# A change to a kernel

A Trainium2 kernel in Tile. Each change is traced through the code before it is run; then its result is given, and at the end why.

## The inputs

From the reference program:

~~~python
kernel_name = 'mk_gnn_resnorm_d1_gnn_r8_e7dcf2'
_drawn_inputs = setup_inputs
def setup_inputs(seed: int=0):
    np.random.seed(seed)
    _w = jnp.asarray
    def _rec_inputs():
        import jax
        import jax.numpy as jnp
        _gk = jax.random.key(seed)
        x = -0.0008691 + 1 * jax.random.normal(jax.random.fold_in(_gk, 1), (12500, 128), jnp.float32)
        src = jax.random.randint(jax.random.fold_in(_gk, 2), (400000,), 0, 12500, jnp.int32)
        dst = jax.random.randint(jax.random.fold_in(_gk, 3), (400000,), 0, 12500, jnp.int32)
        _o = jnp.argsort(dst, stable=True)
        src = src[_o]
        dst = dst[_o]
        edge_type_2 = jax.random.randint(jax.random.fold_in(_gk, 12), (400000,), 0, 2, jnp.int32)
        return (x, src, dst, edge_type_2)
    x, src, dst, edge_type_2 = _rec_inputs()
    def _L0_gnn_setup():
        import jax, jax.numpy as jnp
        import numpy as np
        IN_DIM = 128
        OUT_DIM = 128
        N_NODES = 1250
        N_EDGES = 80000
        key = jax.random.key(seed)
        ks = jax.random.split(key, 9)
        X = jax.random.normal(ks[0], (N_NODES, IN_DIM), dtype=jnp.float32)
        edge_index = jax.random.randint(ks[1], (2, N_EDGES), 0, N_NODES, dtype=jnp.int64)
        edge_types = jax.random.randint(ks[2], (N_EDGES,), 0, 2, dtype=jnp.int64)
        s = 1.0 / np.sqrt(IN_DIM)
        W_data = jax.random.uniform(ks[3], (OUT_DIM, IN_DIM), minval=-s, maxval=s, dtype=jnp.float32)
        b_data = jax.random.uniform(ks[4], (OUT_DIM,), minval=-s, maxval=s, dtype=jnp.float32)
        W_control = jax.random.uniform(ks[5], (OUT_DIM, IN_DIM), minval=-s, maxval=s, dtype=jnp.float32)
        b_control = jax.random.uniform(ks[6], (OUT_DIM,), minval=-s, maxval=s, dtype=jnp.float32)
        W_self = jax.random.uniform(ks[7], (OUT_DIM, IN_DIM), minval=-s, maxval=s, dtype=jnp.float32)
        b_self = jax.random.uniform(ks[8], (OUT_DIM,), minval=-s, maxval=s, dtype=jnp.float32)
        return {'X': X, 'edge_index': edge_index, 'edge_types': edge_types, 'W_data': W_data, 'b_data': b_data, 'W_control': W_control, 'b_control': b_control, 'W_self': W_self, 'b_self': b_self}
    _L0_gnn_all = _L0_gnn_setup()
    _L0_gnn_in = {k: v for k, v in _L0_gnn_all.items() if k in ('W_data', 'b_data', 'W_control', 'b_control', 'W_self', 'b_self')}
    del _L0_gnn_all
    return {'x': x, 'src': src, 'dst': dst, 'edge_type_2': edge_type_2, 'L0_gnn_W_data': _L0_gnn_in['W_data'], 'L0_gnn_b_data': _L0_gnn_in['b_data'], 'L0_gnn_W_control': _L0_gnn_in['W_control'], 'L0_gnn_b_control': _L0_gnn_in['b_control'], 'L0_gnn_W_self': _L0_gnn_in['W_self'], 'L0_gnn_b_self': _L0_gnn_in['b_self']}
def setup_inputs(seed=0):
    import zlib
    import numpy as np
    out = dict(_drawn_inputs(seed))
    spreads = {}
    factors = {'L0_gnn_b_self': 3.344}
    for name, (base, spread) in spreads.items():
        noise = np.random.default_rng([zlib.crc32(name.encode()), seed]).standard_normal(out[name].shape)
        drawn = base * np.exp(spread * noise) if base else spread * noise
        out[name] = jnp.asarray(drawn.astype(out[name].dtype))
    for name, factor in factors.items():
        out[name] = (out[name] * factor).astype(out[name].dtype)
    return out
~~~

## The kernel

This version passes the check below. Parts that the changes do not touch are left out, as marked.

~~~python
from contextlib import ExitStack
import concourse.bass as bass
import concourse.tile as tile
from concourse import mybir
from concourse._compat import with_exitstack
from concourse.masks import make_identity
FP = mybir.dt.float32
BF = mybir.dt.bfloat16
I32 = mybir.dt.int32
AF = mybir.ActivationFunctionType
OP = mybir.AluOpType
AX = mybir.AxisListType
PSUM = bass.MemoryType.PSUM
DRAM = bass.MemoryType.DRAM
P = 128
D = 128
N = 12500
E = 400000
NC = E // P
GC = 125
NG = NC // GC
GN = P * GC * N // E
PB = 5
PL = 25
EC = 20
CQ = EC // 4
NE = 5
NWIN = 2 * NE
LAG = 2
DPC = P * N // E
PAD = 10
PW = DPC + 2 * PAD
EW = 88
AW = PW + DPC * (PL - 1)
WMAX = max(AW, EW)
M0 = 50
R = 640
CAP = 32
NBLK = -(-N // P)
NQ = 25
NCELL = 4 * NQ
OVF = 64
TOP = 7
HOLD = 18
AHEAD = 14
ACC_ROWS = 99 * P
EPS = 1e-5
# ... lines 48 to 63 left out
):
    nc = tc.nc
    const = ctx.enter_context(tc.tile_pool(name="const", bufs=1))
    ident = const.tile([P, P], FP, name="ident")
    make_identity(nc, ident)
    eps = const.tile([P, 1], FP, name="eps")
    nc.vector.memset(eps, EPS)
    wT = const.tile([P, 3, D], FP, name="wT")
    brow = const.tile([1, 3, D], FP, name="brow")
    bad = const.tile([1, 1], I32, name="bad")
# ... lines 74 to 80 left out
def finish_rows(nc, fp, h, rows, k, eps, dest):
    st = fp.tile([P, 2, 6], FP, name="st")
    mv = fp.tile([P, 2, 2], FP, name="mv")
# ... lines 84 to 86 left out
    sd = fp.tile([P, 2], FP, name="sd")
    nc.scalar.activation(sd[:rows, :k], mv[:rows, :k, 1], AF.Sqrt, bias=eps[:rows])
    rs = fp.tile([P, 2], FP, name="rs")
    nc.vector.reciprocal(rs[:rows, :k], sd[:rows, :k])
    nm = fp.tile([P, 2], FP, name="nm")
    nc.vector.scalar_tensor_tensor(nm[:rows, :k], mv[:rows, :k, 0], -1.0, rs[:rows, :k], op0=OP.mult, op1=OP.mult)
    o = fp.tile([P, 2, D], FP, name="o")
# ... lines 94 to 98 left out
def merged(*streams):
    for _, _, u in sorted(((at, k, u) for k, us in enumerate(streams) for at, u in us), key=lambda t: t[:2]):
        u()
def evenly(units, a=0.0, b=1.0):
    return [(a + (b - a) * (k + 0.5) / len(units), u) for k, u in enumerate(units)]
def short_path(ctx, tc, const, ident, eps, wT, brow, bad, x, src, dst, etype, ws, bs, out):
    nc = tc.nc
    keep = ctx.enter_context(tc.tile_pool(name="keep", bufs=1))
    dram = ctx.enter_context(tc.tile_pool(name="dram", bufs=1, space=DRAM))
    scr = ctx.enter_context(tc.tile_pool(name="scr", bufs=3, space=DRAM))
    ld = ctx.enter_context(tc.tile_pool(name="ld", bufs=2))
    pre = ctx.enter_context(tc.tile_pool(name="pre", bufs=2))
    big = ctx.enter_context(tc.tile_pool(name="big", bufs=1))
    two = ctx.enter_context(tc.tile_pool(name="two", bufs=2))
    ps1 = ctx.enter_context(tc.tile_pool(name="ps1", bufs=1, space=PSUM))
    ps2 = ctx.enter_context(tc.tile_pool(name="ps2", bufs=3, space=PSUM))
    psg = ctx.enter_context(tc.tile_pool(name="psg", bufs=2, space=PSUM))
    def side():
        return ps1.tile([P, 512], FP, name="side")
    def windows(g):
        c = g * GC
        for i in range(NE):
            yield "p", i, c, PB
            yield "e", i, c + PB, EC
            c += PB + EC
    def of_p(g, i):
        return PL if g % 2 and i == NE - 1 else PB
    def edges(a, c, n):
        return a[c * P:(c + n) * P].rearrange("(p c) -> p c", c=n)
# ... lines 128 to 132 left out
    def load(g, kind):
        names = ("src", "dst", "typ")
        if kind == "e":
            raw[kind, g] = [ld.tile([P, NE, EC], I32, name=f"e{name}") for name in names]
# ... lines 137 to 141 left out
        else:
            raw[kind, g] = [ld.tile([rows_p, P], I32, name=f"p{name}") for name in names]
# ... lines 144 to 150 left out
    first_i = {k: keep.tile([1, NG, NE], I32, name=f"first_{k}") for k in "ep"}
    def load_first(kind):
        for k, i, c, _ in windows(0):
            if k == kind:
                nc.sync.dma_start(
                    out=first_i[k][:, :, i:i + 1],
                    in_=dst.rearrange("(o g e) -> o g e", o=1, g=NG)[:, :, c * P:c * P + 1],
                )
# ... lines 159 to 161 left out
    near_i = keep.tile([rows_p, NG], I32, name="near_i")
    for kind, i, c, _ in windows(0):
# ... lines 164 to 172 left out
    x3 = keep.tile([P, NBLK, 3, D], BF, name="x3")
    rows3 = dram.tile([N, 3 * D], BF, name="rows3")
    step = 14
    def split_x(pool):
        tiles, units = {}, []
        pieces = [(b, min(step, NBLK - b), P) for b in range(0, NBLK, step)]
        b, m, _ = pieces.pop()
        pieces += [(b, m - 1, P), (b + m - 1, 1, N - (NBLK - 1) * P)]
        def at(t, b, m, rows):
            return t[b * P:b * P + (m - 1) * P + rows, :].rearrange("(k p) d -> p k d", p=rows)
        def fetch(b, m, rows):
            t = tiles[b] = pool.tile([P, step, D], FP, name="xt")[:rows, :m, :]
            nc.scalar.dma_start(out=t, in_=at(x, b, m, rows))
        def split(b, m, rows):
            t = tiles.pop(b)
            h, mm, lo = (x3[:rows, b:b + m, j, :] for j in range(3))
            nc.scalar.copy(h, t)
            nc.vector.tensor_sub(t, t, h)
            nc.scalar.copy(mm, t)
            parted.append(nc.vector.tensor_sub(lo, t, mm))
        def store():
            for b, m, rows in pieces:
                nc.sync.dma_start(
                    out=at(rows3, b, m, rows), in_=x3[:rows, b:b + m].rearrange("p k j d -> p k (j d)")
                )
# ... lines 198 to 201 left out
            def unit(k=k, p=p):
                split(*p)
                if k + ahead < len(pieces):
                    fetch(*pieces[k + ahead])
            units.append(unit)
        return units, store
    split_units, store_rows = split_x(pro.enter_context(tc.tile_pool(name="pro", bufs=4)))
    tmp = early.enter_context(tc.tile_pool(name="tmp", bufs=1))
    wn = tmp.tile([P, 3, D], FP, name="wn")
    bias = keep.tile([P, 2, D], BF, name="bias")
# ... lines 212 to 215 left out
    def iota(shape, pattern, base, mult, name):
        t = tmp.tile([P] + shape, I32, name=name)
        nc.gpsimd.iota(t, pattern=pattern, base=base, channel_multiplier=mult)
        return t
    def table(n, base, name):
        t = keep.tile([P, n], BF, name=name)
        nc.vector.tensor_copy(t, iota([n], [[1, n]], base, 0, f"{name}_i"))
        return t
    cell_col = keep.tile([P, NCELL], BF, name="cell_col")
# ... lines 225 to 230 left out
    ident_b = keep.tile([P, P], BF, name="ident_b")
    nc.vector.tensor_copy(ident_b, ident)
    lane_f = keep.tile([P, 1], FP, name="lane_f")
    nc.vector.tensor_copy(lane_f, iota([1], [[0, 1]], 0, 1, "i3"))
    zero = keep.tile([P, 1], FP, name="zero")
    nc.vector.memset(zero, 0.0)
    start1 = keep.tile([P, 1], FP, name="start1")
# ... lines 238 to 240 left out
    left = keep.tile([P, 1], FP, name="left")
# ... lines 242 to 246 left out
    blks = [keep.tile([P, NE, 2 * EC], BF, name=f"blk{k}") for k in range(3)]
    for t in blks:
        nc.vector.memset(t, -1.0)
    slot_col = keep.tile([P, TOP, OVF], BF, name="slot_col")
    nc.vector.tensor_copy(slot_col, iota([TOP, OVF], [[-1, TOP], [1, OVF]], 0, 0, "i5"))
    om_all = keep.tile([P, TOP + 1, OVF], BF, name="om_all")
    nc.vector.memset(om_all, 0.0)
    ltri = keep.tile([P, 4, P], BF, name="ltri")
    free, own = iota([4, P], [[P // 4, 4], [1, P]], 0, 0, "i6"), iota([4], [[P // 4, 4]], 0, 1, "i7")
    own_f = tmp.tile([P, 4], FP, name="own_f")
# ... lines 257 to 259 left out
    for a in range(4):
        nc.vector.tensor_scalar(ltri[:, a, :], free[:, a, :], own_f[:, a:a + 1], None, op0=OP.is_gt)
    one_col = keep.tile([P, P], BF, name="one_col")
    nc.vector.memset(one_col, 0.0)
    nc.vector.memset(one_col[:, 0:6], 1.0)
    scale = tmp.tile([1, 2, P], BF, name="scale")
    nc.vector.memset(scale[:, 0, :], 128.0)
    nc.vector.memset(scale[:, 1, :], 1.0)
    worst = keep.tile([P, 3, P], FP, name="worst")
    nc.vector.memset(worst, 0.0)
    over_n = keep.tile([P, len(each_e)], BF, name="over_n")
    halves = tmp.tile([1, 2, NG * NE], I32, name="halves")
# ... lines 272 to 275 left out
    halves_b = tmp.tile([1, 2, NG * NE], BF, name="halves_b")
    nc.vector.tensor_copy(halves_b, halves)
    fin0 = side()
    for i in range(2):
        nc.tensor.matmul(fin0[:, :NG * NE], scale[:, i, :], halves_b[:, i, :], start=(i == 0), stop=(i == 1))
    node0 = keep.tile([P, NG, NE], FP, name="node0")
    nc.vector.tensor_copy(node0, fin0[:, :NG * NE].rearrange("p (g w) -> p g w", w=NE))
    def places_after(ins):
        with tc.issue_after(ins.ins):
            places_and_weights()
    def places_and_weights():
        near = raw["near"] = keep.tile([rows_p, NG], FP, name="near")
        from_i = tmp.tile([rows_p, 1], I32, name="from_i")
        from_f = tmp.tile([rows_p, 1], FP, name="from_f")
        nc.gpsimd.iota(from_i, pattern=[[0, 1]], base=-PAD, channel_multiplier=DPC)
        nc.vector.tensor_copy(from_f, from_i)
        for k in range(1, NE):
            ge = raw[f"ge{k}"] = tmp.tile([rows_p, 1], FP, name=f"ge{k}")
            nc.vector.tensor_scalar(
                ge, from_f, float(DPC * PB * k - PAD), float(-DPC * PB), op0=OP.is_ge, op1=OP.mult
            )
        for k in range(1, NE):
            nc.vector.tensor_add(from_f, from_f, raw.pop(f"ge{k}"))
        nc.vector.tensor_scalar(near, near_i, from_f, None, op0=OP.add)
        place = tmp.tile([1, 2, NG, NWIN], FP, name="place")
        ref = tmp.tile([1, NG, NE, 2], I32, name="ref")
        nc.gpsimd.iota(ref, pattern=[[GN, NG], [0, NE], [-PAD, 2]], base=PAD - M0, channel_multiplier=0)
        ref = ref.rearrange("o g e k -> o g (e k)")
        least = tmp.tile([1, NG, NWIN], FP, name="least")
        for i, (_, _, c, _) in enumerate(windows(0)):
            nc.vector.memset(least[:, :, i:i + 1], float(max(0, c * DPC - PAD)))
        for at, k in enumerate("pe"):
                each = place[:, 0].rearrange("o g (i k) -> o g i k", k=2)[:, :, :, at]
                nc.vector.tensor_tensor(
                    each, first_i[k], ref.rearrange("o g (i k) -> o g i k", k=2)[:, :, :, at], op=OP.subtract
                )
        nc.vector.tensor_tensor(place[:, 1], place[:, 0], least, op=OP.max)
        nc.vector.tensor_scalar(place[:, 1], place[:, 1], float(R - WMAX), None, op0=OP.min)
        place_i = raw["place"] = keep.tile([1, NG, NWIN], I32, name="place_i")
        nc.vector.tensor_copy(place_i, place[:, 1])
        nc.vector.tensor_tensor(place[:, 0], place[:, 0], place[:, 1], op=OP.not_equal)
        nc.vector.tensor_reduce(worst[0:1, 2, 0:1], place[:, 0].rearrange("o g w -> o (g w)"), AX.X, OP.max)
        wps = side()
        for i in range(3):
            nc.tensor.transpose(wps[:, i * D:(i + 1) * D], wn[:, i, :], ident)
        nc.scalar.copy(wT, wps[:, :3 * D].rearrange("p (i d) -> p i d", d=D))
    b_parts = dram.tile([3, 3, D], BF, name="b_parts")
    def bparts():
        part = tmp.tile([1, 3, 3, D], BF, name="part")
        rest = tmp.tile([1, 3, D], FP, name="rest")
        nc.vector.tensor_copy(part[:, 0], brow)
        nc.vector.tensor_tensor(rest, brow, part[:, 0], op=OP.subtract)
        nc.vector.tensor_copy(part[:, 1], rest)
        nc.vector.tensor_tensor(part[:, 2], rest, part[:, 1], op=OP.subtract)
        nc.sync.dma_start(
            out=b_parts.rearrange("j i d -> (j i d)").rearrange("(o e) -> o e", o=1),
            in_=part.rearrange("o j i d -> o (j i d)"),
        )
    def bias_rows():
        for at in [at + k for at in range(0, P, CAP) for k in (0, 3)]:
            nc.sync.dma_start(out=bias[at:at + 3, :, :], in_=b_parts[:, 0:2, :])
        nc.sync.dma_start(out=bias[6:9, 0, :], in_=b_parts[:, 2, :])
    codes = {}
    def code_of(rel, typ, width, k, kind):
        rows, n = rel.shape
        w = worst[:rows, k, :n]
        nc.vector.scalar_tensor_tensor(w, rel, float(1 - width), w, op0=OP.add, op1=OP.max)
        nc.vector.scalar_tensor_tensor(w, rel, -1.0, w, op0=OP.mult, op1=OP.max)
        second = pre.tile([rows, n], FP, name=f"{kind}sec")
        nc.vector.tensor_scalar(second, typ, 0.0, float(width), op0=OP.not_equal, op1=OP.mult)
        code = pre.tile([rows, n], FP, name=f"{kind}code")
        nc.vector.scalar_tensor_tensor(code, rel, 1.0 if kind == "e" else 0.0, second, op0=OP.add, op1=OP.add)
        return code
    def twice(name, t):
        t2 = pre.tile(list(t.shape) + [2], BF, name=name, bufs=3)
        nc.scalar.copy(t2, t.rearrange("p (n o) -> p n o", o=1).to_broadcast(list(t2.shape)))
        return t2
    def prep_p(g):
        s, d, t = raw.pop(("p", g))
        n = rows_p
        sf = pre.tile([n, P], FP, name="psf")
        rel = pre.tile([n, P], FP, name="prel")
        def first():
            nc.vector.tensor_copy(sf, s)
            nc.vector.tensor_scalar(rel, d, raw["near"][:, g:g + 1], None, op0=OP.subtract)
            codes["n", g] = code_of(rel, t, PW, 0, "p")
        def then():
            ps = side()
            nc.tensor.transpose(ps[:, :n], sf, ident[:n, :n])
            nc.tensor.transpose(ps[:, 128:128 + n], codes.pop(("n", g)), ident[:n, :n])
            idx = pre.tile([P, n], I32, name="pidx", bufs=3)
            nc.scalar.copy(idx, ps[:, :n])
            codes["p", g] = (idx, twice("pcol2", ps[:, 128:128 + n]))
        return [first, then]
    def prep_e(g):
        s, d, t = (a.rearrange("p i c -> p (i c)") for a in raw.pop(("e", g)))
        n = NE * EC
        rel = pre.tile([P, n], FP, name="erel")
        shape = [P, NE, EC]
        nc.vector.tensor_tensor(
            rel.rearrange("p (i c) -> p i c", c=EC), d.rearrange("p (i c) -> p i c", c=EC),
            node0[:, g].rearrange("p (i o) -> p i o", o=1).to_broadcast(shape), op=OP.subtract,
        )
        code = code_of(rel, t, EW, 1, "e")
        parts = pre.tile([P, 2, n], I32, name="parts")
# ... lines 381 to 384 left out
        pk = pre.tile([P, n], FP, name="pk")
        nc.vector.scalar_tensor_tensor(pk, s, 256.0, code, op0=OP.mult, op1=OP.add)
        vals2 = pre.tile([P, n, 2, 2], BF, name="vals2", bufs=3)
# ... lines 388 to 390 left out
    slots = {}
    def select(sel, col, code2):
        rows, n, width = sel.shape
        shape = [rows, n, width // 2, 2]
        nc.vector.tensor_tensor(
            sel.rearrange("p n (w t) -> p n w t", t=2),
            col[:rows].rearrange("p (o w t) -> p o w t", o=1, t=2).to_broadcast(shape),
            code2.rearrange("p n (o t) -> p n o t", o=1).to_broadcast(shape),
            op=OP.is_equal,
        )
        return sel
    def spare_slots(w, at):
        if w < 0:
            return [lambda: None] * 4
        s = slots[w]
        def over_before():
            nc.tensor.matmul(
                at["ahead"][:, 500:501], ltri[:, 0, :], over_n[:, w:w + 1], start=True, stop=True, skip_group_check=True
            )
        def over_matrix():
            s["om"] = om_all.rearrange("p k o -> p (k o)")
            nc.vector.tensor_scalar(om_all[:, :TOP], slot_col, at["ahead"][:, 500:501], None, op0=OP.is_equal)
        def turn():
            for k in range(TOP):
                nc.tensor.matmul(
                    at["rk"][:, 504:507], s["om"][:, k * OVF:k * OVF + P], s["bits"][:, :, k],
                    start=(k == 0), stop=(k == TOP - 1), skip_group_check=True,
                )
        def keep():
            code = s["code"][:OVF, NQ - 1:NQ]
            nc.scalar.copy(code, at["rk"][:OVF, 506:507].rearrange("p (n o) -> p n o", o=1).to_broadcast(list(code.shape)))
            part = two.tile([OVF, 2], FP, name="part")
            nc.scalar.copy(part, at["rk"][:OVF, 504:506])
            idx = two.tile([OVF, 1], I32, name="idx")
            nc.scalar.activation(idx, part[:, 0:1], AF.Identity, bias=part[:, 1:2], scale=128.0)
            s["idx"] = idx
        return [over_before, over_matrix, turn, keep]
    def give_slots(w):
        g, i = each_e[w]
# ... lines 430 to 432 left out
        def block_matrix():
            O = s["held"] = two.tile([P, EC * NCELL], BF, name="O")
            s["O"] = O.rearrange("p (c j) -> p c j", j=NCELL)
            select(s["O"], cell_col, blk2)
        def same_lane():
            eq = big.tile([P, EC, EC], BF, name="eq")
            shape = [P, EC, EC // 2, 2]
            run = bass.AP(tensor=blk.tensor, offset=blk.offset, ap=[blk.ap[0], [1, EC], [2, EC // 2], [1, 2]])
            nc.vector.tensor_tensor(
                eq.rearrange("p a (b t) -> p a b t", t=2),
                blk2.rearrange("p a (o t) -> p a o t", o=1).to_broadcast(shape),
                run,
                op=OP.is_equal,
            )
            s["eq"] = eq
        def fours():
            h = s["prod"] = big.tile([P, EC, NCELL], BF, name="prod")
            nc.vector.tensor_add(h[:, :2 * CQ], s["O"][:, :2 * CQ], s["O"][:, 2 * CQ:])
            nc.vector.tensor_add(h[:, 2 * CQ:3 * CQ], h[:, :CQ], h[:, CQ:2 * CQ])
        def before():
            s["ahead"] = side()
            cols = s["ahead"][:, :CQ * NCELL].rearrange("p (c j) -> p c j", j=NCELL)
            for a in range(4):
                cells = slice(a * NQ, (a + 1) * NQ)
                nc.tensor.matmul(
                    cols[:, :, cells], ltri[:, a, :], s["prod"][:, 2 * CQ:3 * CQ, cells],
                    start=(a == 0), stop=(a == 3), skip_group_check=True,
                )
            spares = s["spares"] = spare_slots(w - 1, s)
            spares[0]()
        def ranks():
            ahead = two.tile([P, NCELL], BF, name="ahead")
            with nc.allow_low_precision(reason="whole numbers; those over 256 need not be exact"):
                nc.vector.tensor_reduce(
                    ahead, s["ahead"][:, :CQ * NCELL].rearrange("p (c j) -> p j c", j=NCELL), AX.X, OP.add
                )
            prod = s["prod"]
# ... lines 470 to 473 left out
            half = big.tile([P, EC, h], BF, name="half")
# ... lines 475 to 477 left out
            found = two.tile([P, EC], FP, name="found")
            nc.vector.tensor_reduce(found, half[:, :, :26], AX.X, OP.add)
            rank = s["rank"] = two.tile([P, EC, 2], BF, name="rank")
            nc.vector.tensor_copy(rank, found.rearrange("p (c o) -> p c o", o=1).to_broadcast([P, EC, 2]))
        def over():
            key = two.tile([P, EC], FP, name="key")
            nc.vector.scalar_tensor_tensor(key, s["rank"][:, :, 0], CAP - 0.5, pk, op0=OP.is_ge, op1=OP.mult)
            top = two.tile([P, 8], FP, name="top")
            nc.vector.max(top, key)
            full = two.tile([P, 8], FP, name="full")
            nc.vector.tensor_scalar(full, top, 0.0, None, op0=OP.is_gt)
            with nc.allow_low_precision(reason="a whole number up to 8"):
                nc.vector.tensor_reduce(over_n[:, w:w + 1], full, AX.X, OP.add)
            top_i = two.tile([P, 8], I32, name="top_i")
            nc.vector.tensor_copy(top_i, top)
            bits = two.tile([P, 3, 8], I32, name="bits")
# ... lines 494 to 498 left out
            s["bits"] = two.tile([P, 3, 8], BF, name="bits_b")
            nc.scalar.copy(s["bits"], bits)
        def rank_matrix():
            rm = select(big.tile([P, EC, CAP], BF, name="rm"), rank_col, s["rank"])
            rv = s["rv"] = two.tile([P, EC, 2, CAP], BF, name="rv")
            shape = [P, EC, 2, CAP // 2, 2]
            nc.vector.tensor_tensor(
                rv.rearrange("p c v (r t) -> p c v r t", t=2),
                rm.rearrange("p c (o r t) -> p c o r t", o=1, t=2).to_broadcast(shape),
                vals2.rearrange("p c v (o t) -> p c v o t", o=1).to_broadcast(shape),
                op=OP.mult,
            )
        def put():
            s["rk"] = side()
            for c in range(EC):
                m = P if c < EC - 1 else NCELL
                nc.tensor.matmul(
                    s["rk"][:m, :2 * CAP], s["held"][:, c * NCELL:c * NCELL + m], s["rv"][:, c].rearrange("p v r -> p (v r)"),
                    start=(c == 0), stop=(c == EC - 1), skip_group_check=True,
                )
        def spread():
            cell = s["cell"] = two.tile([P, 2 * CAP], BF, name="cell")
            nc.scalar.copy(cell, s["rk"][:, :2 * CAP])
            there = scr.tile([NCELL, CAP], BF, name="there")
            nc.sync.dma_start(out=there[:, :], in_=cell[:NCELL, :CAP])
            pick = s["pick"] = two.tile([P, NCELL, CAP], BF, name="pick")
            nc.sync.dma_start(
                out=pick.rearrange("p j r -> p (j r)"),
                in_=there.rearrange("(o j) r -> o (j r)", o=1).to_broadcast([P, NCELL * CAP]),
            )
        def turn_codes():
            for a in range(4):
                nc.tensor.matmul(
                    s["rk"][CAP * a:CAP * (a + 1), 100:100 + NQ], s["cell"][:, CAP:], ident_b[:, a * NQ:(a + 1) * NQ],
                    start=True, stop=True, skip_group_check=True,
                )
        def keep_codes():
            s["spares"][2]()
            rk = s["rk"]
            code = s["code"] = two.tile([P, NQ, 2], BF, name="code")
            at = rk[:, 100:100 + NQ].rearrange("p (n o) -> p n o", o=1)
            nc.scalar.copy(code, at.to_broadcast(list(code.shape)))
            s["spares"][3]()
# ... lines 542 to 545 left out
    def pick_matrix(w):
        def half(a, b):
            t = slots[w]["pick"][:, a:b].rearrange("p j r -> p (j r)")
            nc.vector.tensor_scalar(t, t, lane_f, None, op0=OP.is_equal)
        return [(0.6, lambda: half(0, NCELL))]
    acc, added, parts_in = {}, [], {}
    def sums():
        return ps2.tile([P, 512], FP, name="sums")
    def cells_of(ps, width, k):
        return ps[:, k * 2 * width:(k + 1) * 2 * width]
    def add_rows(out, msg, sel, start, stop):
        for j in range(3):
            nc.tensor.matmul(
                out, msg[:, j * D:(j + 1) * D], sel, start=(start and j == 0), stop=stop, skip_group_check=True
            )
    lap = R - GN
    acc_start = dram.tile([P, 4, R], FP, name="acc_start")
    def begin_acc(g):
        if g not in acc:
            acc[g] = fp.tile([P, 4, R], FP, name="acc")
            if g > 1:
                nc.sync.dma_start(out=acc[g], in_=acc_start)
                return
            at = lap if g else 0
            for cells, start in (
                (acc[g][:, 0:2, :], zero), (acc[g][:, 2, at:], start1), (acc[g][:, 3, :], zero), (acc[g][:, 2, :at], zero)
            ):
                if cells.shape[-1]:
                    shape = list(cells.shape)
                    start = start.rearrange("p (o c) -> p o c", o=1) if len(shape) == 3 else start
                    nc.scalar.copy(cells, start.to_broadcast(shape))
            if g == 1:
                nc.sync.dma_start(out=acc_start, in_=acc[g])
    def pass_on(g):
        assert parts_in[g] == NWIN - g % 2
        if g + 1 < NG:
            begin_acc(g + 1)
            added.append(nc.vector.tensor_add(acc[g + 1][:, :, :lap], acc[g + 1][:, :, :lap], acc[g][:, :, GN:]))
    def accumulate(g, i, ps, wide, width):
        begin_acc(g)
        parts_in[g] = parts_in.get(g, 0) + 1
        with tc.issue_after(added[-2].ins) if len(added) > 1 else ExitStack():
            at = nc.vector.value_load(raw["place"][0:1, g, i:i + 1], min_val=0, max_val=R - WMAX)
        win = acc[g][:, :, bass.ds(at, width)]
        added.append(nc.vector.tensor_add(win, win, ps[:, :4 * wide].rearrange("p (a w) -> p a w", w=wide)[:, :, :width]))
    to_fetch = [(g, i, c) for g in range(NG) for i in range(NE) for c in range(of_p(g, i))]
    fetched, due, spare = [], [], []
    def fetch():
        g, i, c = to_fetch.pop(0)
        msg = mp.tile([P, 3 * D], BF, name="msg")
        at = i * PB + c
        fetched.append(msg)
        return nc.gpsimd.indirect_dma_start(
            out=msg, out_offset=None, in_=rows3[:, :],
            in_offset=bass.IndirectOffsetOnAxis(ap=codes["p", g][0][:, at:at + 1], axis=0),
        )
    def paced(now, gate):
        if spare:
            gather = spare.pop()()
        elif to_fetch and due[len(due) - len(to_fetch)] <= now:
            gather = fetch()
        else:
            return
        tc.add_manual_dep(
            gather.ins, gate.ins.name,
            mybir.DependencyInfo(mybir.DependencyClass.Sync, mybir.DependencyReason.DATA), reason="paced",
        )
    def gathered(g, i):
        n = of_p(g, i)
        s = {}
        def choose():
            sel = sp.tile([P, PL, 2 * PW], BF, name="psel")[:, :n]
            s["sel"] = select(sel, near_col, codes["p", g][1][:, i * PB:i * PB + n])
        def chunk(c):
# ... lines 620 to 627 left out
            add_rows(rows, s["msg"], sel, c == 0, c == n - 1)
            nc.tensor.matmul(cnt, one_col, sel, start=False, stop=(c == n - 1), skip_group_check=True)
            if c == n - 1:
                accumulate(g, 2 * i, s["ps"], AW, PW + DPC * (n - 1))
        return evenly([lambda c=c: chunk(c) for c in range(n)])
    def spare_rows(w):
        msg = slots[w]["last"] = two.tile([P, 3 * D], BF, name="last")
        return nc.gpsimd.indirect_dma_start(
            out=msg[:OVF, :], out_offset=None, in_=rows3[:, :],
            in_offset=bass.IndirectOffsetOnAxis(ap=slots[w]["idx"], axis=0),
        )
    def picked(w, tiled, ending, fin_used, before):
# ... lines 640 to 642 left out
        def choose(q0, n=8):
            sel = select(sp.tile([P, 9, 2 * EW], BF, name="esel")[:, :n], code_col, slots[w]["code"][:, q0:q0 + n])
            for k in range(n):
                s["sel"][q0 + k] = sel[:, k]
        def pick(ps, q, a0=0):
            for a in range(a0, 4):
                last = nc.tensor.matmul(
                    ps[CAP * a:CAP * (a + 1), :], slots[w]["pick"][:, a * NQ + q, :],
                    x3[:, 4 * q + a - a0].rearrange("p j d -> p (j d)"), start=True, stop=True, skip_group_check=True,
                )
            return last
        def rows(q):
            ps = psg.tile([P, pair, 512], FP, name="got")
            msg = two.tile([P, pair, 3 * D], BF, name="emsg", bufs=5)
            for k in range(pair):
                last = pick(ps[:, k, :3 * D], q + k)
                s["msg"][q + k] = msg[:, k, :]
            nc.scalar.copy(msg, ps[:, :, :3 * D])
            return last
        def last_rows():
            q = NQ - 1
            ps = psg.tile([P, pair, 512], FP, name="got")[:, 0] if fin_used else side()
            pick(ps[:, :3 * D], q, 2)
            nc.scalar.copy(s["msg"][q][OVF:, :], ps[OVF:, :3 * D])
        def count(q):
            if q == 0:
                s["ps"] = sums()
            nc.tensor.matmul(
                cells_of(s["ps"], EW, 1)[CAP * (q % 4):CAP * (q % 4 + 1), :], one_col[:, :CAP], s["sel"][q],
                start=(q < 4), stop=(q + 4 >= NQ), skip_group_check=True,
            )
        def add(q0, q1):
            for q in range(q0, q1):
                add_rows(cells_of(s["ps"], EW, 0), s["msg"].pop(q), s["sel"][q], False, q == NQ - 1)
        def unit(t):
            if t == 1 and w > 0:
                spare.append(lambda: spare_rows(w))
            for q in range(t * per, (t + 1) * per, pair):
# ... lines 681 to 690 left out
            if t == 2:
                assert not spare
                s["msg"][NQ - 1] = slots[w]["last"]
            if t == 3:
                choose(16, 9)
# ... lines 696 to 698 left out
            if t == turns - 2:
                last_rows()
            if t == 1 and before:
                before()
            if t > 0:
# ... lines 704 to 706 left out
        def end():
            early, *more = tiled.get(turns, [lambda: None])
            early()
            add((turns - 1) * per, NQ)
            for u in more:
                u()
            accumulate(g, 2 * i + 1, s["ps"], EW, EW)
        turns = (NQ - 1) // per
        return evenly([lambda t=t: unit(t) for t in range(turns)]), end
    soon = {NE - 2: (0, 1, 2), NE - 1: (3, 4)}
    assert (starts["p"][NE - 1]) * DPC - PAD >= 3 * (P - 3)
    def finish(g, ks):
        full = P - 3
        tiles = []
        for k in ks:
            a, b = min(k * full, GN), min(k * full + full, GN + M0)
            a = M0 if g == 0 and k == 0 else a
            tiles.append((g * GN - M0 + a, a, b - a))
        return finish_batch(g, tiles)
    def finish_batch(g, tiles):
        s = {}
        k = len(tiles)
        full = max(t[2] for t in tiles)
        def begin():
            s["xs"] = fp.tile([P, 4, D], FP, name="xs")
            for i, (_, _, rows) in enumerate(tiles):
                if rows < full:
                    nc.vector.memset(s["xs"][:, i, :], 1.0)
            for i, (n, _, rows) in enumerate(tiles):
                nc.sync.dma_start(out=s["xs"][:rows, i, :], in_=x[n:n + rows, :])
        def counts():
            a, b = tiles[0][1], tiles[-1][1] + tiles[-1][2]
            cnt = fp.tile([P, 2, 512], BF, name="cnt", bufs=1)
            s["cnt"] = cnt[:, :, :b - a]
            nc.scalar.copy(s["cnt"], acc[g][:, 2:4, a:b])
            nc.vector.scalar_tensor_tensor(
                s["cnt"], s["cnt"], left, acc[g][:, 2:4, a:b], op0=OP.mult, op1=OP.add
            )
        def turn():
            ps = side()
            s["xT"] = fp.tile([P, 512], FP, name="xT", bufs=1)
            for i, (_, _, rows) in enumerate(tiles):
                nc.tensor.transpose(ps[:, i * P:i * P + rows], s["xs"][:rows, i, :], ident[:rows, :rows])
            for i, (_, _, rows) in enumerate(tiles):
                nc.scalar.copy(s["xT"][:, i * P:i * P + rows], ps[:, i * P:i * P + rows])
        def product(i):
            if i == 0:
                s["ph"] = side()
            _, c, rows = tiles[i]
            terms = [(s["xT"][:, i * P:i * P + rows], wT[:, 2, :])]
            terms += [(acc[g][:, t, c:c + rows], wT[:, t, :]) for t in range(2)]
            at = c - tiles[0][1]
            terms += [(s["cnt"][:, t, at:at + rows], bias[:, t, :]) for t in range(2)]
            for j, (left, right) in enumerate(terms):
                nc.tensor.matmul(
                    s["ph"][:rows, i * D:(i + 1) * D], left, right, start=(j == 0), stop=(j == len(terms) - 1)
                )
        def norm():
            h = s["h"] = fp.tile([P, 4, D], FP, name="h")
            st = fp.tile([P, 4, 6], FP, name="st")
            mv = s["mv"] = fp.tile([P, 4, 2], FP, name="mv")
            for i, (_, _, rows) in enumerate(tiles):
                nc.vector.scalar_tensor_tensor(
                    h[:rows, i, :], s["ph"][:rows, i * D:(i + 1) * D], 0.0, s["xs"][:rows, i, :], op0=OP.max, op1=OP.add
                )
            for i, (_, _, rows) in enumerate(tiles):
                if rows < full:
                    nc.vector.memset(mv[:, i, :], 1.0)
                nc.vector.bn_stats(st[:rows, i, :], h[:rows, i, :])
                nc.vector.bn_aggr(mv[:rows, i, :], st[:rows, i, :])
        def write():
            h, mv = s["h"], s["mv"]
            rows = full
            sd = fp.tile([P, 4], FP, name="sd")
            nc.scalar.activation(sd[:rows, :k], mv[:rows, :k, 1], AF.Sqrt, bias=eps[:rows])
            rs = fp.tile([P, 4], FP, name="rs")
            nc.vector.reciprocal(rs[:rows, :k], sd[:rows, :k])
            nm = fp.tile([P, 4], FP, name="nm")
            nc.vector.scalar_tensor_tensor(
                nm[:rows, :k], mv[:rows, :k, 0], -1.0, rs[:rows, :k], op0=OP.mult, op1=OP.mult
            )
            for i, (n, _, r) in enumerate(tiles):
                nc.scalar.activation(
                    h[:r, i, :], h[:r, i, :], AF.Identity, bias=nm[:r, i:i + 1], scale=rs[:r, i:i + 1]
                )
                nc.sync.dma_start(out=out[n:n + r, :], in_=h[:r, i, :])
        return [begin, counts, turn] + [lambda i=i: product(i) for i in range(k)] + [norm, write]
    pairs = len(each_e)
    begun = {}
    def last_spares():
        at = {"ahead": side()}
        s = spare_slots(pairs - 1, at)
        def turn():
            at["rk"] = side()
            s[2]()
        return {6: [lambda: None, turn, s[3]]}, [(0.1, s[0]), (0.28, s[1])]
    def begin_slots(w):
        slots[w], a, b = give_slots(w)
        begun[w] = b
        return [u for _, u in a]
    def all_slots(w):
        units = begin_slots(w) + [u for _, u in begun.pop(w)]
        return units + [u for t in sorted(slots[w]["tiled"]) for u in slots[w]["tiled"][t]]
    split_units.pop(0)()
    prep_e(0)
    merged([(1.5, lambda: places_after(parted[2]))], evenly(all_slots(0) + all_slots(1)), evenly(split_units))
    bparts()
    early.close()
    pro.close()
    mp = ctx.enter_context(tc.tile_pool(name="msg", bufs=HOLD))
    sp = ctx.enter_context(tc.tile_pool(name="sel", bufs=2))
    fp = ctx.enter_context(tc.tile_pool(name="fin", bufs=2))
    merged(pick_matrix(0))
    for u in begin_slots(2):
        u()
    store_rows()
    spare_rows(0)
    bias_rows()
    load(1, "e")
    load(1, "p")
    for u in prep_p(0):
        u()
    chunks, closed, rest = {}, {}, []
    total = sum(of_p(g, i) for g in range(NG) for i in range(NE))
    n = 0
    for p in range(NG * NE):
        for _, u in gathered(*divmod(p, NE)):
            at = LAG + (n + 0.5) * (pairs - LAG) / total
            chunks.setdefault(int(at), []).append((at % 1, u))
            due.append(at)
            n += 1
        closed.setdefault(int(at), []).append(p)
    due[:] = [(LAG - 0.1) * (k + 0.5) / AHEAD for k in range(AHEAD)] + due[:-AHEAD]
    def ending():
        pass
    for w in range(pairs):
        g, i = each_e[w]
        more = []
        if i == 1 and g + 1 < NG:
            more.append((0.1, lambda: prep_e(g + 1)))
        if i == 1 and g + 1 < NG:
            more += evenly(prep_p(g + 1), 0.1, 0.7)
        if i == 3 and g + 2 < NG:
            load(g + 2, "e")
            load(g + 2, "p")
        tiled, begin = {}, []
        if w + 2 < pairs:
            tiled, begin = slots[w + 2]["tiled"], begun.pop(w + 2)
        elif w + 2 == pairs:
            tiled, begin = last_spares()
        if w + 3 < pairs:
            more += [(0.55, lambda: [u() for u in begin_slots(w + 3)])]
        units, ending = picked(w, tiled, ending, bool(rest), begin.pop(0)[1] if begin else None)
        merged(
            chunks.pop(w, []),
            units,
            begin,
            pick_matrix(w + 1) if w + 1 < pairs else [],
            more,
            evenly(rest, 0.1),
        )
        slots.pop(w)
        rest = []
        for p in closed.pop(w, []):
            gp, ip = divmod(p, NE)
            if ip == NE - 1:
                rest.append(lambda gp=gp: pass_on(gp))
                if gp < NG - 1:
                    rest += finish(gp, range(4))
                if gp + 2 < NG:
                    rest.append(lambda gp=gp: begin_acc(gp + 2))
            if gp == NG - 1 and ip in soon:
                rest += finish(gp, soon[ip])
    ending()
    for u in rest:
        u()
    far = keep.tile([P, 5], FP, name="far")
    nc.vector.tensor_reduce(far[:, :3], worst, AX.X, OP.max)
    nc.vector.tensor_reduce(far[:, 3:4], over_n, AX.X, OP.max)
    nc.vector.tensor_scalar(far[:, 3:4], far[:, 3:4], float(TOP), None, op0=OP.subtract)
    pf = side()
    nc.tensor.matmul(pf[:, :pairs], one_col, over_n, start=True, stop=True)
    nc.vector.tensor_reduce(far[:, 4:5], pf[:, :pairs], AX.X, OP.max)
    nc.vector.tensor_scalar(far[:, 4:5], far[:, 4:5], float(OVF), None, op0=OP.subtract)
    nc.vector.tensor_single_scalar(far, far, 0.0, op=OP.is_gt)
    nc.tensor.transpose(pf[:5, 128:128 + P], far, ident)
    most4 = keep.tile([5, 1], FP, name="most4")
    nc.vector.tensor_reduce(most4, pf[:5, 128:128 + P], AX.X, OP.max)
    nc.tensor.transpose(pf[:1, 256:261], most4, ident[:5, :5])
    one_i = keep.tile([1, 1], FP, name="one_i")
    nc.vector.tensor_reduce(one_i, pf[:1, 256:261], AX.X, OP.max)
    nc.vector.tensor_copy(bad, one_i)
def long_path(ctx, tc, ident, eps, wT, brow, x, src, dst, etype, out):
    nc = tc.nc
    dram = ctx.enter_context(tc.tile_pool(name="dram", bufs=1, space=DRAM))
    lc = ctx.enter_context(tc.tile_pool(name="lconst", bufs=1))
    lw = ctx.enter_context(tc.tile_pool(name="lwork", bufs=3))
    lps = ctx.enter_context(tc.tile_pool(name="lps", bufs=1, space=PSUM))
    blocks = [(t, min(2, N // P - t), P) for t in range(0, N // P, 2)] + [(N // P, 1, N % P)]
    table = dram.tile([2 * N, D], FP, name="table")
    acc = dram.tile([ACC_ROWS, D], FP, name="acc")
    zeros = lc.tile([P, 33 * D], FP, name="zeros")
    nc.vector.memset(zeros, 0.0)
    acc_z = acc.rearrange("(p r) d -> p (r d)", p=P)
    for i in range(3):
        nc.sync.dma_start(out=acc_z[:, i * 33 * D:(i + 1) * 33 * D], in_=zeros)
    ones = lc.tile([1, P], FP, name="lones")
    nc.vector.memset(ones, 1.0)
    before = lc.tile([P, P], FP, name="before")
    nc.vector.memset(before, 1.0)
    nc.gpsimd.affine_select(
        out=before, in_=before, pattern=[[-1, P]], compare_op=OP.is_gt, fill=0.0, base=0, channel_multiplier=1
    )
    spare_i = lc.tile([P, 1], I32, name="spare_i")
    nc.gpsimd.iota(spare_i, pattern=[[0, 1]], base=N, channel_multiplier=1)
    spare = lc.tile([P, 1], FP, name="spare")
    nc.vector.tensor_copy(spare, spare_i)
    def rows_T(t, k, rows):
        xt = lw.tile([P, 2, D], FP, name="lx")
        n0, nn = t * P, (k - 1) * P + rows
        nc.scalar.dma_start(out=xt[:rows, :k, :], in_=x[n0:n0 + nn, :].rearrange("(k p) d -> p k d", p=rows))
        pT = lps.tile([P, 2, P], FP, name="lpT")
        for i in range(k):
            nc.tensor.transpose(pT[:, i, :rows], xt[:rows, i, :], ident[:rows, :rows])
        xT = lw.tile([P, 2, P], FP, name="lxT")
        nc.scalar.copy(xT[:, :k, :rows], pT[:, :k, :rows])
        return xt, xT
    table2 = table.rearrange("(n t) d -> n (t d)", t=2)
    for t, k, rows in blocks:
        n0, nn = t * P, (k - 1) * P + rows
        _, xT = rows_T(t, k, rows)
        y = lw.tile([P, 2, 2 * D], FP, name="y")
        for i in range(k):
            pY = lps.tile([P, 2 * D], FP, name="pY")
            nc.tensor.matmul(pY[:rows, :], xT[:, i, :rows], wT[:, 0:2, :], start=True, stop=False)
            nc.tensor.matmul(pY[:rows, :], ones[:, :rows], brow[:, 0:2, :], start=False, stop=True)
            nc.scalar.copy(y[:rows, i, :], pY[:rows, :])
        nc.sync.dma_start(out=table2[n0:n0 + nn, :].rearrange("(k p) d -> p k d", p=rows), in_=y[:rows, :k, :])
    def column(a, c):
        t = lw.tile([P, 1], I32, name="col_i")
        nc.sync.dma_start(out=t, in_=a.rearrange("(c p o) -> c p o", p=P, o=1)[bass.ds(c, 1)].rearrange("c p o -> p (c o)"))
        f = lw.tile([P, 1], FP, name="col_f")
        return t, f
    with tc.For_i(0, NC, 1) as c:
        s_i, s_f = column(src, c)
        nc.vector.tensor_copy(s_f, s_i)
        t_i, t_f = column(etype, c)
        nc.vector.tensor_scalar(t_f, t_i, 0.0, None, op0=OP.not_equal)
        row = lw.tile([P, 1], I32, name="row")
        nc.vector.tensor_scalar(row, s_f, 2.0, t_f, op0=OP.mult, op1=OP.add)
        d_i, d_f = column(dst, c)
        nc.vector.tensor_copy(d_f, d_i)
        away = lw.tile([P, 1], FP, name="away")
        nc.vector.tensor_sub(away, spare, d_f)
        msg = lw.tile([P, D], FP, name="lmsg")
        nc.gpsimd.indirect_dma_start(
            out=msg, out_offset=None, in_=table[:, :], in_offset=bass.IndirectOffsetOnAxis(ap=row, axis=0)
        )
        pd = lps.tile([P, P], FP, name="pd")
        nc.tensor.transpose(pd, d_f.to_broadcast([P, P]), ident)
        same = lw.tile([P, P], FP, name="same")
        nc.vector.tensor_scalar(same, pd, d_f, None, op0=OP.is_equal)
        prior = lw.tile([P, P], FP, name="prior")
        nc.vector.tensor_mul(prior, same, before)
        dup = lw.tile([P, 1], FP, name="dup")
        nc.vector.tensor_reduce(dup, prior, AX.X, OP.max)
        to = lw.tile([P, 1], I32, name="to")
        nc.vector.tensor_scalar(to, dup, away, d_f, op0=OP.mult, op1=OP.add)
        pm = lps.tile([P, D], FP, name="pm")
        nc.tensor.matmul(pm, same, msg, start=True, stop=True)
        old = lw.tile([P, D], FP, name="old")
        nc.gpsimd.indirect_dma_start(
            out=old, out_offset=None, in_=acc[:, :], in_offset=bass.IndirectOffsetOnAxis(ap=to, axis=0)
        )
        nc.vector.tensor_add(old, old, pm)
        nc.gpsimd.indirect_dma_start(
            out=acc[:, :], out_offset=bass.IndirectOffsetOnAxis(ap=to, axis=0), in_=old, in_offset=None
        )
    for t, k, rows in blocks:
        n0, nn = t * P, (k - 1) * P + rows
        at = lambda a: a[n0:n0 + nn, :].rearrange("(k p) d -> p k d", p=rows)
        xt, xT = rows_T(t, k, rows)
        s = lw.tile([P, 2, D], FP, name="s")
        nc.sync.dma_start(out=s[:rows, :k, :], in_=at(acc))
        ph = lps.tile([P, 2, D], FP, name="lph")
        for i in range(k):
            nc.tensor.matmul(ph[:rows, i, :], xT[:, i, :rows], wT[:, 2, :], start=True, stop=False)
            nc.tensor.matmul(ph[:rows, i, :], ones[:, :rows], brow[:, 2, :], start=False, stop=True)
        nc.vector.tensor_add(s[:rows, :k, :], s[:rows, :k, :], ph[:rows, :k, :])
        h = lw.tile([P, 2, D], FP, name="h")
        nc.vector.scalar_tensor_tensor(
            h[:rows, :k, :], s[:rows, :k, :], 0.0, xt[:rows, :k, :], op0=OP.max, op1=OP.add
        )
        finish_rows(nc, lw, h, rows, k, eps, at(out))
_INS = [
# ... lines 1002 to 1004 left out
def kernel(**inputs):
# ... lines 1006 to 1010 left out
    for name in _INS:
        a = _np.ascontiguousarray(inputs[name])
        arrays[f"in_{name}_dram"] = a
        args.append(
            nc.dram_tensor(f"in_{name}_dram", a.shape, mybir.dt.from_np(a.dtype), kind="ExternalInput").ap()
        )
    args.append(nc.dram_tensor("out_0_dram", (N, D), FP, kind="ExternalOutput").ap())
# ... lines 1018 to 1022 left out
~~~

## The check

Each version is built for the chip and then run in the instruction-level simulator with its race detector on. The run must end, and the outputs must be finite and agree with the reference within bounds. A version can fail by a data race, a semaphore race, a deadlock, NaN or inf, wrong values, a read of memory that it has not written, or a refusal by the build. The simulator fills memory that was never written with NaN and refuses most reads of bytes that still belong to an earlier tile. Tile gives a tile its slot at its first write; tiles of one tag take their slots in the order in which the code first writes them, while other ready work may be reordered; a deadlock over slots is found when the kernel is built. The race detector takes semaphore waits and drains, with what follows from them, as order. Queue order serves between TensorE's matmuls and transposes, except in the row-tile case below; on another engine it does not order a compute instruction's write after an earlier compute instruction's read, whatever the distance. It also counts as data races, when nothing orders them, two engines on one PSUM bank and 32-partition quadrant, reads included; two matmuls from different row tiles of one tiling mode into one bank and quadrant; and two Pool instructions in which different Q7 cores both read or both write the same 16 partitions, the cores being counted from each operand's start partition. A wait on an engine's compute instruction covers its earlier compute instructions. Most reads of SBUF or PSUM bytes last written under another tensor's name are refused, padding included.

## Change 1, to the kernel above

~~~diff
--- before.py
+++ after.py
@@ -800,6 +800,23 @@
             at["rk"] = side()
             s[2]()
         return {6: [lambda: None, turn, s[3]]}, [(0.1, s[0]), (0.28, s[1])]
+    def check_all():
+        far = keep.tile([P, 5], FP, name="far")
+        nc.vector.tensor_reduce(far[:, :3], worst, AX.X, OP.max)
+        nc.vector.tensor_reduce(far[:, 3:4], over_n, AX.X, OP.max)
+        nc.vector.tensor_scalar(far[:, 3:4], far[:, 3:4], float(TOP), None, op0=OP.subtract)
+        pf = side()
+        nc.tensor.matmul(pf[:, :pairs], one_col, over_n, start=True, stop=True)
+        nc.vector.tensor_reduce(far[:, 4:5], pf[:, :pairs], AX.X, OP.max)
+        nc.vector.tensor_scalar(far[:, 4:5], far[:, 4:5], float(OVF), None, op0=OP.subtract)
+        nc.vector.tensor_single_scalar(far, far, 0.0, op=OP.is_gt)
+        nc.tensor.transpose(pf[:5, 128:128 + P], far, ident)
+        most4 = keep.tile([5, 1], FP, name="most4")
+        nc.vector.tensor_reduce(most4, pf[:5, 128:128 + P], AX.X, OP.max)
+        nc.tensor.transpose(pf[:1, 256:261], most4, ident[:5, :5])
+        one_i = keep.tile([1, 1], FP, name="one_i")
+        nc.vector.tensor_reduce(one_i, pf[:1, 256:261], AX.X, OP.max)
+        nc.vector.tensor_copy(bad, one_i)
     def begin_slots(w):
         slots[w], a, b = give_slots(w)
         begun[w] = b
@@ -856,6 +873,10 @@
             tiled, begin = last_spares()
         if w + 3 < pairs:
             more += [(0.55, lambda: [u() for u in begin_slots(w + 3)])]
+        if w + 1 == pairs:
+            closes = [at for at, _ in chunks[w]][-1 - of_p(NG - 1, NE - 1)]
+            (xs, *most), (xs2, cnt2, turn2, *last) = (finish(NG - 1, soon[i]) for i in (NE - 2, NE - 1))
+            more += [(0.05, xs), (0.06, xs2), (0.15, turn2), (0.3, check_all)] + evenly(most, closes + 0.01, 0.97)
         units, ending = picked(w, tiled, ending, bool(rest), begin.pop(0)[1] if begin else None)
         merged(
             chunks.pop(w, []),
@@ -875,27 +896,9 @@
                     rest += finish(gp, range(4))
                 if gp + 2 < NG:
                     rest.append(lambda gp=gp: begin_acc(gp + 2))
-            if gp == NG - 1 and ip in soon:
-                rest += finish(gp, soon[ip])
     ending()
-    for u in rest:
+    for u in rest + [cnt2] + last:
         u()
-    far = keep.tile([P, 5], FP, name="far")
-    nc.vector.tensor_reduce(far[:, :3], worst, AX.X, OP.max)
-    nc.vector.tensor_reduce(far[:, 3:4], over_n, AX.X, OP.max)
-    nc.vector.tensor_scalar(far[:, 3:4], far[:, 3:4], float(TOP), None, op0=OP.subtract)
-    pf = side()
-    nc.tensor.matmul(pf[:, :pairs], one_col, over_n, start=True, stop=True)
-    nc.vector.tensor_reduce(far[:, 4:5], pf[:, :pairs], AX.X, OP.max)
-    nc.vector.tensor_scalar(far[:, 4:5], far[:, 4:5], float(OVF), None, op0=OP.subtract)
-    nc.vector.tensor_single_scalar(far, far, 0.0, op=OP.is_gt)
-    nc.tensor.transpose(pf[:5, 128:128 + P], far, ident)
-    most4 = keep.tile([5, 1], FP, name="most4")
-    nc.vector.tensor_reduce(most4, pf[:5, 128:128 + P], AX.X, OP.max)
-    nc.tensor.transpose(pf[:1, 256:261], most4, ident[:5, :5])
-    one_i = keep.tile([1, 1], FP, name="one_i")
-    nc.vector.tensor_reduce(one_i, pf[:1, 256:261], AX.X, OP.max)
-    nc.vector.tensor_copy(bad, one_i)
 def long_path(ctx, tc, ident, eps, wT, brow, x, src, dst, etype, out):
     nc = tc.nc
     dram = ctx.enter_context(tc.tile_pool(name="dram", bufs=1, space=DRAM))
~~~

### Trace

1. The diff, hunk by hunk.
   - Hunk 1 moves the closing check into `check_all()`. It uses `far`, `most4` and `one_i` in `keep`, one `side()` bank, and writes `bad`.
   - Hunk 2, on the last trip (`w + 1 == pairs`), builds both `finish` batches of group `NG - 1`. It puts `xs`, `xs2`, `turn2`, `check_all` and `most` into `more`. Tags touched are `xs`, `xT`, `cnt`, `h`, `st`, `mv`, `sd`, `rs`, `nm` in `fp`, and `side` in `ps1`.
   - Hunk 3 drops `rest += finish(gp, soon[ip])`, drops the inline check, and runs `rest + [cnt2] + last` at the end.

2. Numbers. GC=125, NC=3125, NG=25, DPC=4, GN=500. `assert parts_in[g] == NWIN - g % 2`, with `of_p` giving 25 chunks for odd g at i=4, means that odd groups lack one "e" window. So pairs = 13·5 + 12·4 = 113, and the last trip is w=112, group 24, i=4. The total of chunks is 13·25 + 12·45 = 865, and the spacing is 111/865 = 0.1283.
   For n=857..864, `at` = 112.038, .166, .294, .423, .551, .679, .808, .936. `chunks[112]` therefore has 8 entries, and index -1-5 = -6 is entry 2, at 0.294, which is chunk 859, the last of "p" window 3. `closes` is 0.294, as intended.

3. The unpacking. `finish_batch` returns `[begin, counts, turn]`, the products, `norm`, `write`. Batch A (`soon[3]`, tiles 0,1,2) has 8 units: `xs` = begin, `most` = counts, turn, p0, p1, p2, norm, write. Batch B (`soon[4]`, tiles 3,4) gives `xs2`, `cnt2`, `turn2`, and `last` = p0, p1, norm, write. All units of both batches are issued once.
   Times: xs .05, xs2 .06, turn2 .15, check_all .30. `most` lies evenly in .304 to .97: counts .352, turn .447, p0 .542, p1 .637, p2 .732, norm .827, write .922. After the merge come `ending()`, `pass_on(24)`, cnt2, then `last`.

4. Does batch A read `acc[24]` before its columns 0..374 are complete? Window "p" 3 closes at .294, before counts at .352. Window "e" 3 is added by the `ending` of w=111, called inside `unit` on lines left out. An outside bound exists: for g=22 the last "p" chunk is at about 103.95, so `pass_on(22)` runs at about .14 of w=104, while "e" window (22,4) is w=103, and the assert on `parts_in` passes. So `ending` is called before about .14, that is, by unit t=0 at .083.
   Windows i=4 start at `least` = 390 or more, above 375. Batch A's values would be complete.

5. Does `check_all` at .30 read everything? `over_n[:, 112]` belongs to `give_slots(112)`: begun at w=109, its remaining units issued at w=110. The last `prep_e` and `prep_p` run in group 23, and these write `worst`. Nothing later writes either. The matmul, transposes and reductions are the removed ones unchanged, and `bad` is written under its own name. That part is closed.

6. `side` has one slot (`ps1`, bufs=1). Users at w=112 in code order: turn2's `ps` (.15), `pf` (.30), A's `ps` (.447), A's `ph` (.542), then `last_rows` at t = turns-2 (unit at .75, `fin_used` False since `rest` from w=111 is empty), then B's `ph`. A's `ph` is read by norm at .827, after `last_rows` in code; norm depends on nothing in that later `side` tile, so it can be scheduled ahead. No cycle arises through `side` by itself.

7. `xs` has bufs=2: A takes one slot, B the other, and earlier batches are finished with at w=110. There is no third, so this tag holds.

8. `xT` is one slot: `s["xT"] = fp.tile([P, 512], FP, name="xT", bufs=1)`. In the old order A's turn, products, norm and write all preceded B's turn, so A's `xT` was released before B's first write. In the new order B's `turn2` writes its `xT` first, at .15, and A's `turn` writes another `xT` at .447.
   Who reads B's `xT`? Only B's products, `terms = [(s["xT"][...], wT[:, 2, :])]`, in `last`. So A's first write of `xT` needs B's products p0 and p1 done. Can they be scheduled ahead of A's turn, since other ready work may be reordered?

9. What B's products need. Their terms also contain `(s["cnt"][:, t, at:at + rows], bias[:, t, :])`, so they need `cnt2`. The tile is `cnt = fp.tile([P, 2, 512], BF, name="cnt", bufs=1)`, also one slot. A's `counts` is written first, at .352; `cnt2` comes after `ending()`. Tiles of one tag are first written in code order, so `cnt2` waits for the release of A's `cnt`.
   A's `cnt` is read by A's products p0..p2, and the release follows every accessor. Those products also read A's `xT`.

10. The chain closed by hand:
   - A's `xT` (slot 0 of 1) waits for B's `xT` to be released.
   - B's `xT` is released after B's products.
   - B's products read B's `cnt`, whose slot (0 of 1) waits for A's `cnt`.
   - A's `cnt` is released after A's products.
   - A's products read A's `xT`, the first item.
   The two single-slot tags are taken in opposite orders by the two batches (B first for `xT`, A first for `cnt`), each held until products that need both. No engine order or timing enters; reordering cannot break it.

11. Is there a second link of the same kind? B's products also read `acc[24]` at columns 375 and up, written by accumulations of windows i=4 at .936 and in `ending()`. B's `ph` in `ps1` also comes after A's `ph` in first-write order, and A's `ph` is written by products that need A's `xT`. That closes a second cycle through `side`: A's `xT` → B's products → B's `ph` slot → A's `ph` released → A's products → A's `xT`. Even a second `cnt` buffer would leave this one.

12. Weighing. The reads in `check_all` and the accumulation order hold, and no new operand breaks an engine rule: the moved instructions are on VectorE, ScalarE and TensorE, with single PSUM inputs. Lines left out of `unit` and `chunk` do not touch `xT` or the `finish` units. The slot cycle over `xT`, `cnt` and `side` is certain on every schedule and would be met when the kernel is built, before any value is computed. The forecast is a deadlock.

Verdict before the run: it deadlocks (chance of passing: 3 in 100).

### Result

The version deadlocked.

~~~text
DeadlockException: Deadlock detected!
Tile xT_51250 (needed by I-51254, InstTensorCopy from kernel.py::751) is waiting for a slot of tag 'xT' (without tag= or offset=, a tile's tag is its name) of pool 'fin' (bufs=1); all of that tag's slots are held by xT_51117.
If the tiles on a line above must be live at the same time, raise bufs= for their tag or give some of them another tag.
  line 1021, in kernel: with tile.TileContext(nc) as tc:
~~~

## Trying a fix

Steps 8 to 11 found this. The message's xT_51250 is the first batch's tile and xT_51117, holding the one slot (bufs=1), is what turn2 took at 0.15. The repair can give xT the order of cnt and side; moving turn2 behind write does so without space.

~~~diff
--- before.py
+++ after.py
@@ -877,5 +877,5 @@
             closes = [at for at, _ in chunks[w]][-1 - of_p(NG - 1, NE - 1)]
             (xs, *most), (xs2, cnt2, turn2, *last) = (finish(NG - 1, soon[i]) for i in (NE - 2, NE - 1))
-            more += [(0.05, xs), (0.06, xs2), (0.15, turn2), (0.3, check_all)] + evenly(most, closes + 0.01, 0.97)
+            more += [(0.05, xs), (0.06, xs2), (0.3, check_all)] + evenly(most, closes + 0.01, 0.97) + [(0.98, turn2)]
         units, ending = picked(w, tiled, ending, bool(rest), begin.pop(0)[1] if begin else None)
         merged(
~~~

The first batch now takes xT, cnt and its side banks before the second in every case, and its write at about 0.92 precedes turn2 at 0.98, so both cycles open. No tile is added and no space total changes. The remaining risk is the side tile of last_rows at 0.75, which must wait for norm at 0.83; norm needs nothing from it, so it can be scheduled ahead. A pass is likely. Chance of passing: 84 in 100.

The patched version passed the check.

The run confirms that with B's `turn2` at 0.98 the slots no longer deadlock; the patched version was not run on a chip. The patch cures the fault and gives up B's early transposes, and with them the overlap planned at 0.15. The forecast's "last_rows at 0.75" rests on six turns, to which the key 6 in `last_spares` points, though `per` is left out. `bufs=2` on `xT` would open both cycles too, for 2 KiB more per partition; no run tested it.

## Why change 1 failed

The deciding rule is Tile's, as the check states it: tiles of one tag are first written in code order, so no reordering of ready work helps. Before the change the two batches ran one after the other. All of A's units preceded B's `turn`, so A came first in `xT`, `cnt` and `side`, and its tiles could be released before B needed the slots.

On a chip. The build stops while the instructions are being ordered, so no program exists and nothing reaches a chip.

The trace in hindsight. Steps 8 to 10 decided it, and the message's tag 'xT' agrees.

Step 6 is incomplete: "Users at w=112 in code order: turn2's `ps` (.15)" omits `at["rk"] = side()`, which `last_spares` puts in `tiled` of w=111. If `turns` is 6, `end` runs that in w=112, by step 4's bound before 0.15. It closes no cycle.

Step 12 is false in "the moved instructions are on VectorE, ScalarE and TensorE": `begin`, moved to 0.05 and 0.06, issues `nc.sync.dma_start`. Its words on left-out lines of `unit` and `chunk` are a guess.

Step 4's 0.083 and step 6's 0.75 rest on the same six turns. The second cycle of step 11 is absent from the patched version, in which A comes first in `xT` and in `side`.

To carry over. When a change interleaves the units of two batches that share tags with `bufs=1`, list each such tag's first writes in code order; if one batch comes first in one tag and second in another, and each batch can release neither of its two tiles until an instruction that needs both, to read or to write, has run, the slots deadlock.
